# Choice of which field pairs take the one-hot table lookup, and the per-engine event order that follows from it

A Trainium2 kernel in raw Bass, reviewed for correctness before it was run.

## The reference

~~~python
import numpy as np
import jax
import jax.numpy as jnp
def _softmax(x, axis=-1):
    return jax.nn.softmax(x, axis=axis)
def _gelu(x):
    return jax.nn.gelu(x, approximate=True)
def _silu(x):
    return jax.nn.silu(x)
def _sigmoid(x):
    return jax.nn.sigmoid(x)
def _layernorm(x, axis=-1, eps=1e-05):
    m = jnp.mean(x, axis=axis, keepdims=True)
    v = jnp.var(x, axis=axis, keepdims=True)
    return (x - m) / jnp.sqrt(v + eps)
def _scatter_add(tgt, idx, src, axis=0):
    return tgt.at[idx].add(src)
def _segment_sum(src, seg, n):
    return jax.ops.segment_sum(src, seg, n)
kernel_name = 'mk_dlrm_tower_d1_rec_r8_a5b8d8'
def setup_inputs(seed: int=0):
    np.random.seed(seed)
    _w = jnp.asarray
    def _rec_inputs():
        import jax
        import jax.numpy as jnp
        _tk = jax.random.key(seed)
        dense_ctx = jax.random.normal(jax.random.fold_in(_tk, 190), (512, 16), jnp.float32)
        ids = jnp.stack([jax.random.randint(jax.random.fold_in(_tk, 200 + f), (512,), 0, v, jnp.int32) for f, v in enumerate([1250, 1250, 1250, 1000, 12500, 12500, 1000, 1250, 125000, 1000, 1000, 1250, 1250, 1000, 12500, 12500, 1000, 12500, 1000, 125000, 12500, 1000, 1000, 12500, 1000, 12500, 12500, 1000, 1250, 12500, 1000, 12500])], axis=1)
        tbl_0 = 0.05 * jax.random.normal(jax.random.fold_in(_tk, 500 + 0), (1250, 64), jnp.float32)
        tbl_1 = 0.05 * jax.random.normal(jax.random.fold_in(_tk, 500 + 1), (1250, 64), jnp.float32)
        tbl_2 = 0.05 * jax.random.normal(jax.random.fold_in(_tk, 500 + 2), (1250, 64), jnp.float32)
        tbl_3 = 0.05 * jax.random.normal(jax.random.fold_in(_tk, 500 + 3), (1000, 64), jnp.float32)
        tbl_4 = 0.05 * jax.random.normal(jax.random.fold_in(_tk, 500 + 4), (12500, 64), jnp.float32)
        tbl_5 = 0.05 * jax.random.normal(jax.random.fold_in(_tk, 500 + 5), (12500, 64), jnp.float32)
        tbl_6 = 0.05 * jax.random.normal(jax.random.fold_in(_tk, 500 + 6), (1000, 64), jnp.float32)
        tbl_7 = 0.05 * jax.random.normal(jax.random.fold_in(_tk, 500 + 7), (1250, 64), jnp.float32)
        tbl_8 = 0.05 * jax.random.normal(jax.random.fold_in(_tk, 500 + 8), (125000, 64), jnp.float32)
        tbl_9 = 0.05 * jax.random.normal(jax.random.fold_in(_tk, 500 + 9), (1000, 64), jnp.float32)
        tbl_10 = 0.05 * jax.random.normal(jax.random.fold_in(_tk, 500 + 10), (1000, 64), jnp.float32)
        tbl_11 = 0.05 * jax.random.normal(jax.random.fold_in(_tk, 500 + 11), (1250, 64), jnp.float32)
        tbl_12 = 0.05 * jax.random.normal(jax.random.fold_in(_tk, 500 + 12), (1250, 64), jnp.float32)
        tbl_13 = 0.05 * jax.random.normal(jax.random.fold_in(_tk, 500 + 13), (1000, 64), jnp.float32)
        tbl_14 = 0.05 * jax.random.normal(jax.random.fold_in(_tk, 500 + 14), (12500, 64), jnp.float32)
        tbl_15 = 0.05 * jax.random.normal(jax.random.fold_in(_tk, 500 + 15), (12500, 64), jnp.float32)
        tbl_16 = 0.05 * jax.random.normal(jax.random.fold_in(_tk, 500 + 16), (1000, 64), jnp.float32)
        tbl_17 = 0.05 * jax.random.normal(jax.random.fold_in(_tk, 500 + 17), (12500, 64), jnp.float32)
        tbl_18 = 0.05 * jax.random.normal(jax.random.fold_in(_tk, 500 + 18), (1000, 64), jnp.float32)
        tbl_19 = 0.05 * jax.random.normal(jax.random.fold_in(_tk, 500 + 19), (125000, 64), jnp.float32)
        tbl_20 = 0.05 * jax.random.normal(jax.random.fold_in(_tk, 500 + 20), (12500, 64), jnp.float32)
        tbl_21 = 0.05 * jax.random.normal(jax.random.fold_in(_tk, 500 + 21), (1000, 64), jnp.float32)
        tbl_22 = 0.05 * jax.random.normal(jax.random.fold_in(_tk, 500 + 22), (1000, 64), jnp.float32)
        tbl_23 = 0.05 * jax.random.normal(jax.random.fold_in(_tk, 500 + 23), (12500, 64), jnp.float32)
        tbl_24 = 0.05 * jax.random.normal(jax.random.fold_in(_tk, 500 + 24), (1000, 64), jnp.float32)
        tbl_25 = 0.05 * jax.random.normal(jax.random.fold_in(_tk, 500 + 25), (12500, 64), jnp.float32)
        tbl_26 = 0.05 * jax.random.normal(jax.random.fold_in(_tk, 500 + 26), (12500, 64), jnp.float32)
        tbl_27 = 0.05 * jax.random.normal(jax.random.fold_in(_tk, 500 + 27), (1000, 64), jnp.float32)
        tbl_28 = 0.05 * jax.random.normal(jax.random.fold_in(_tk, 500 + 28), (1250, 64), jnp.float32)
        tbl_29 = 0.05 * jax.random.normal(jax.random.fold_in(_tk, 500 + 29), (12500, 64), jnp.float32)
        tbl_30 = 0.05 * jax.random.normal(jax.random.fold_in(_tk, 500 + 30), (1000, 64), jnp.float32)
        tbl_31 = 0.05 * jax.random.normal(jax.random.fold_in(_tk, 500 + 31), (12500, 64), jnp.float32)
        _rk = jax.random.fold_in(_tk, 7)
        W_top1 = 0.0441942 * jax.random.normal(jax.random.fold_in(_tk, 801), (512, 512), jnp.float32)
        W_top2 = 0.0441942 * jax.random.normal(jax.random.fold_in(_tk, 802), (512, 256), jnp.float32)
        W_top3 = 0.0625 * jax.random.normal(jax.random.fold_in(_tk, 803), (256, 1), jnp.float32)
        b_top1 = jnp.zeros((512,), jnp.float32)
        b_top2 = jnp.zeros((256,), jnp.float32)
        return (dense_ctx, ids, tbl_0, tbl_1, tbl_2, tbl_3, tbl_4, tbl_5, tbl_6, tbl_7, tbl_8, tbl_9, tbl_10, tbl_11, tbl_12, tbl_13, tbl_14, tbl_15, tbl_16, tbl_17, tbl_18, tbl_19, tbl_20, tbl_21, tbl_22, tbl_23, tbl_24, tbl_25, tbl_26, tbl_27, tbl_28, tbl_29, tbl_30, tbl_31, W_top1, b_top1, W_top2, b_top2, W_top3)
    dense_ctx, ids, tbl_0, tbl_1, tbl_2, tbl_3, tbl_4, tbl_5, tbl_6, tbl_7, tbl_8, tbl_9, tbl_10, tbl_11, tbl_12, tbl_13, tbl_14, tbl_15, tbl_16, tbl_17, tbl_18, tbl_19, tbl_20, tbl_21, tbl_22, tbl_23, tbl_24, tbl_25, tbl_26, tbl_27, tbl_28, tbl_29, tbl_30, tbl_31, W_top1, b_top1, W_top2, b_top2, W_top3 = _rec_inputs()
    def _L0_rec_setup():
        import jax, jax.numpy as jnp
        import numpy as np
        B = 256
        NUM_FIELDS = 32
        EMBED = 64
        P = NUM_FIELDS * (NUM_FIELDS - 1) // 2
        _ROW, _COL = np.triu_indices(NUM_FIELDS, k=1)
        ROW_IDX = jnp.asarray(_ROW, dtype=jnp.int32)
        COL_IDX = jnp.asarray(_COL, dtype=jnp.int32)
        key = jax.random.key(seed)
        k1, k2 = jax.random.split(key)
        emb_inputs = jax.random.normal(k1, (B, NUM_FIELDS, EMBED), dtype=jnp.float32)
        fan_in = P * EMBED
        fan_out = EMBED
        std = float(np.sqrt(2.0 / (fan_in + fan_out)))
        kernel = jax.random.normal(k2, (EMBED, P, EMBED), dtype=jnp.float32) * std
        return {'emb_inputs': emb_inputs, 'kernel': kernel}
    _L0_rec_all = _L0_rec_setup()
    _L0_rec_in = {k: v for k, v in _L0_rec_all.items() if k in ('kernel',)}
    del _L0_rec_all
    return {'dense_ctx': dense_ctx, 'ids': ids, 'tbl_0': tbl_0, 'tbl_1': tbl_1, 'tbl_2': tbl_2, 'tbl_3': tbl_3, 'tbl_4': tbl_4, 'tbl_5': tbl_5, 'tbl_6': tbl_6, 'tbl_7': tbl_7, 'tbl_8': tbl_8, 'tbl_9': tbl_9, 'tbl_10': tbl_10, 'tbl_11': tbl_11, 'tbl_12': tbl_12, 'tbl_13': tbl_13, 'tbl_14': tbl_14, 'tbl_15': tbl_15, 'tbl_16': tbl_16, 'tbl_17': tbl_17, 'tbl_18': tbl_18, 'tbl_19': tbl_19, 'tbl_20': tbl_20, 'tbl_21': tbl_21, 'tbl_22': tbl_22, 'tbl_23': tbl_23, 'tbl_24': tbl_24, 'tbl_25': tbl_25, 'tbl_26': tbl_26, 'tbl_27': tbl_27, 'tbl_28': tbl_28, 'tbl_29': tbl_29, 'tbl_30': tbl_30, 'tbl_31': tbl_31, 'W_top1': W_top1, 'b_top1': b_top1, 'W_top2': W_top2, 'b_top2': b_top2, 'W_top3': W_top3, 'L0_rec_kernel': _L0_rec_in['kernel']}
def reference(dense_ctx, ids, tbl_0, tbl_1, tbl_2, tbl_3, tbl_4, tbl_5, tbl_6, tbl_7, tbl_8, tbl_9, tbl_10, tbl_11, tbl_12, tbl_13, tbl_14, tbl_15, tbl_16, tbl_17, tbl_18, tbl_19, tbl_20, tbl_21, tbl_22, tbl_23, tbl_24, tbl_25, tbl_26, tbl_27, tbl_28, tbl_29, tbl_30, tbl_31, W_top1, b_top1, W_top2, b_top2, W_top3, L0_rec_kernel):
    import jax
    import jax.numpy as jnp
    def _L0_rec_ref(emb_inputs, kernel):
        import jax, jax.numpy as jnp
        import numpy as np
        B = 256
        NUM_FIELDS = 32
        EMBED = 64
        P = NUM_FIELDS * (NUM_FIELDS - 1) // 2
        _ROW, _COL = np.triu_indices(NUM_FIELDS, k=1)
        ROW_IDX = jnp.asarray(_ROW, dtype=jnp.int32)
        COL_IDX = jnp.asarray(_COL, dtype=jnp.int32)
        p = emb_inputs[:, ROW_IDX]
        q = emb_inputs[:, COL_IDX]
        return jnp.einsum('bne,hne,bnh->bn', p, kernel, q)
    e = jnp.stack([tbl_0[ids[:, 0]], tbl_1[ids[:, 1]], tbl_2[ids[:, 2]], tbl_3[ids[:, 3]], tbl_4[ids[:, 4]], tbl_5[ids[:, 5]], tbl_6[ids[:, 6]], tbl_7[ids[:, 7]], tbl_8[ids[:, 8]], tbl_9[ids[:, 9]], tbl_10[ids[:, 10]], tbl_11[ids[:, 11]], tbl_12[ids[:, 12]], tbl_13[ids[:, 13]], tbl_14[ids[:, 14]], tbl_15[ids[:, 15]], tbl_16[ids[:, 16]], tbl_17[ids[:, 17]], tbl_18[ids[:, 18]], tbl_19[ids[:, 19]], tbl_20[ids[:, 20]], tbl_21[ids[:, 21]], tbl_22[ids[:, 22]], tbl_23[ids[:, 23]], tbl_24[ids[:, 24]], tbl_25[ids[:, 25]], tbl_26[ids[:, 26]], tbl_27[ids[:, 27]], tbl_28[ids[:, 28]], tbl_29[ids[:, 29]], tbl_30[ids[:, 30]], tbl_31[ids[:, 31]]], axis=1)
    z = _L0_rec_ref(e, L0_rec_kernel)
    z = z.reshape(z.shape[0], -1)
    h = jnp.concatenate([z, dense_ctx], axis=1)
    h = jnp.maximum(h @ W_top1 + b_top1, 0.0)
    h = jnp.maximum(h @ W_top2 + b_top2, 0.0)
    y = h @ W_top3
    return y
_drawn_inputs = setup_inputs
def setup_inputs(seed=0):
    import zlib
    import numpy as np
    out = dict(_drawn_inputs(seed))
    spreads = {'b_top1': (0.0, 0.1), 'b_top2': (0.0, 0.1)}
    factors = {'tbl_0': 8.0,
     'tbl_1': 8.0,
     'tbl_2': 8.0,
     'tbl_3': 8.0,
     'tbl_4': 8.0,
     'tbl_5': 8.0,
     'tbl_6': 8.0,
     'tbl_7': 8.0,
     'tbl_8': 8.0,
     'tbl_9': 8.0,
     'tbl_10': 8.0,
     'tbl_11': 8.0,
     'tbl_12': 8.0,
     'tbl_13': 8.0,
     'tbl_14': 8.0,
     'tbl_15': 8.0,
     'tbl_16': 8.0,
     'tbl_17': 8.0,
     'tbl_18': 8.0,
     'tbl_19': 8.0,
     'tbl_20': 8.0,
     'tbl_21': 8.0,
     'tbl_22': 8.0,
     'tbl_23': 8.0,
     'tbl_24': 8.0,
     'tbl_25': 8.0,
     'tbl_26': 8.0,
     'tbl_27': 8.0,
     'tbl_28': 8.0,
     'tbl_29': 8.0,
     'tbl_30': 8.0,
     'tbl_31': 8.0,
     'L0_rec_kernel': 8.0}
    for name, (base, spread) in spreads.items():
        noise = np.random.default_rng([zlib.crc32(name.encode()), seed]).standard_normal(out[name].shape)
        drawn = base * np.exp(spread * noise) if base else spread * noise
        out[name] = jnp.asarray(drawn.astype(out[name].dtype))
    for name, factor in factors.items():
        out[name] = (out[name] * factor).astype(out[name].dtype)
    return out
~~~

## The kernel before

This version passed the check below.

~~~python
from contextlib import ExitStack
import numpy as np
import concourse.bass as bass
from concourse import mybir
F32 = mybir.dt.float32
F32R = mybir.dt.float32r
BF16 = mybir.dt.bfloat16
I32 = mybir.dt.int32
I16 = mybir.dt.int16
ALU = mybir.AluOpType
ACT = mybir.ActivationFunctionType
P = 128
FIELDS = 32
EMBED = 64
BATCH = 512
BT = BATCH // P
NK = FIELDS // 2
DENSE = 16
HID1, HID2 = 512, 256
M1, M2 = HID1 // P, HID2 // P
GROUPS = [(k, j) for k in range(NK) for j in range(k + 1)]
GROUP_C = [[2 * k, 2 * k + 1] if j < k else [2 * k + 1] for k, j in GROUPS]
TILES = [(g, i, c, GROUPS[g][1]) for g, cs in enumerate(GROUP_C) for i, c in enumerate(cs)]
FIRST_TILE = [next(t for t, x in enumerate(TILES) if x[0] == g) for g in range(len(GROUPS))]
NT = len(TILES)
GROUP_END = [sum(k + 1 for k in range(n + 1)) for n in range(NK)]
CHUNK = 16
BLOCKS = CHUNK // 2
NQ = NT // CHUNK
CC = BLOCKS * P
ZT = 64
NZ = NT // ZT
BATCH_T = 4
LOOKED_UP = [0, 3]
GATHERED = [k for k in range(NK) if k not in LOOKED_UP]
TP = 125
PARTS = 3
E_SLOTS, X_SLOTS, R_SLOTS, H_SLOTS, S_SLOTS, T_SLOTS, P_SLOTS = 4, 2, 3, 2, 5, 3, 7
O_SLOTS = 6
SUM_LAG = 2
Z_LAG = 2
X_LEAD = 13
def z_row(t, i):
    return t // ZT, 32 * (t % BATCH_T) + 2 * ((t % ZT) // BATCH_T) + i
def tile_fields(t):
    _, _, c, j = TILES[t]
    return [(2 * j, c), (2 * j + 1, c)]
def turn(k):
    return 0 if k == 0 else max((k - 1) ** 2, k * k - X_LEAD)
def split_turn(q):
    return q - 10 if q < 2 else 2 * q - 3 if q < S_SLOTS else CHUNK * (q - S_SLOTS + 1) + 2
def dlrm_tower(nc, dense_z, ids, ids_up, row_ids, tables, k_tiles, w1, w2, w3, b1, b2, out):
    rows = {f: tables[f].shape[0] // TP for k in LOOKED_UP for f in (2 * k, 2 * k + 1)}
    max_rows = max(rows.values())
    assert all(rows[f] * TP == tables[f].shape[0] for f in rows)
    lookups = {k: [(i, r) for r in range(max_rows) for i in range(2) if r < rows[2 * k + i]] for k in LOOKED_UP}
    first_lookup = {k: sum(len(lookups[n]) for n in LOOKED_UP if n < k) for k in LOOKED_UP}
    ctx = ExitStack()
    with ctx:
        def sb(name, shape, dt=F32):
            return ctx.enter_context(nc.sbuf_tensor(name, shape, dt))
        def ps(name, shape):
            return ctx.enter_context(nc.psum_tensor(name, shape, F32))
        def sem(name):
            return ctx.enter_context(nc.semaphore(name))
        ids_sb = sb("ids_sb", [P, BT, FIELDS], I32)
        emb = sb("emb", [P, E_SLOTS, BT, 2 * EMBED])
        table = sb("table", [TP, 2, max_rows * EMBED])
        parts = sb("parts", [TP, PARTS, 2, max_rows * EMBED], BF16)
        one_hot = sb("one_hot", [TP, O_SLOTS, BATCH], BF16)
        ids_short = sb("ids_short", [TP, len(rows), BATCH], I16)
        row_ids_sb = sb("row_ids_sb", [TP, len(rows), max_rows])
        ident = sb("ident", [P, P])
        ones_at = sb("ones_at", [P, 62])
        feat = sb("feat", [P, NK, BATCH])
        feat_hi = sb("feat_hi", [P, X_SLOTS, BATCH], F32R)
        feat_lo = sb("feat_lo", [P, X_SLOTS, BATCH], F32R)
        x_hi = sb("x_hi", [P, X_SLOTS, 2, BATCH], F32R)
        x_lo = sb("x_lo", [P, X_SLOTS, 2, BATCH], F32R)
        k_raw = sb("k_raw", [P, R_SLOTS, CC])
        k_hi = sb("k_hi", [P, H_SLOTS, CC], F32R)
        k_lo = sb("k_lo", [P, H_SLOTS, CC], F32R)
        k_st = sb("k_st", [P, S_SLOTS, 2, CC], F32R)
        prod = sb("prod", [P, P_SLOTS, 2, BATCH])
        z_sb = sb("z_sb", [P, NZ, BATCH])
        w1_sb = sb("w1_sb", [P, NZ, HID1])
        ids_wide = w1_sb[:].bitcast(I32)
        w2_sb = sb("w2_sb", [P, M1, HID2])
        w3_sb = sb("w3_sb", [P, M2])
        b1_sb = sb("b1_sb", [P, M1])
        b2_sb = sb("b2_sb", [P, M2])
        h1_sb = prod[:, 0:2, :, :].rearrange("p a b n -> p (a b) n")
        h2_sb = prod[:, 2, :, :]
        y_sb = sb("y_sb", [1, BATCH])
        t_ps = ps("t_ps", [P, T_SLOTS, 2, BATCH])
        z_ps = ps("z_ps", [P, BATCH])
        f_ps = ps("f_ps", [P, BATCH])
        ids_loaded = sem("ids_loaded")
        consts_made = sem("consts_made")
        zeroed = sem("zeroed")
        ids_wide_loaded = sem("ids_wide_loaded")
        ids_short_made = sem("ids_short_made")
        tables_loaded = sem("tables_loaded")
        part1_made = sem("part1_made")
        rest_made = sem("rest_made")
        part2_made = sem("part2_made")
        part3_made = sem("part3_made")
        one_hot_made = sem("one_hot_made")
        one_hot_used = sem("one_hot_used")
        gathered = [sem(f"gathered{i}") for i in range(E_SLOTS)]
        f_transposed = sem("f_transposed")
        f_copied = sem("f_copied")
        fl_made = sem("fl_made")
        xh_placed = sem("xh_placed")
        xl_placed = [sem(f"xl_placed{i}") for i in range(X_SLOTS)]
        k_loaded = [sem(f"k_loaded{i}") for i in range(R_SLOTS)]
        kh_made = sem("kh_made")
        kh_placed = sem("kh_placed")
        kl_made = sem("kl_made")
        kl_placed = [sem(f"kl_placed{i}") for i in range(S_SLOTS)]
        t_made = sem("t_made")
        p_made = sem("p_made")
        summed = sem("summed")
        z_made = sem("z_made")
        w_loaded = sem("w_loaded")
        h1_summed = sem("h1_summed")
        h1_made = sem("h1_made")
        h2_summed = sem("h2_summed")
        h2_made = sem("h2_made")
        y_summed = sem("y_summed")
        y_made = sem("y_made")
        y_stored = sem("y_stored")
        W_DMAS = 2 * NZ + 4
        def tiles_gone(eng, t):
            if t > 0:
                eng.wait_ge(t_made, TILES[t - 1][0] + 1)
        def x_slot_free(eng, k):
            if k >= X_SLOTS:
                eng.wait_ge(t_made, GROUP_END[k - X_SLOTS])
        block = ctx.enter_context(nc.Block())
        @block.sync
        def _(sp):
            sp.dma_start(ids_sb[:], ids.rearrange("(t p) f -> p t f", p=P)).then_inc(ids_loaded, 16)
            sp.dma_start(ids_wide, ids_up.broadcast_to([P, len(rows), BATCH])).then_inc(ids_wide_loaded, 16)
            sp.dma_start(row_ids_sb[:], row_ids).then_inc(ids_wide_loaded, 16)
            def load_tables(k):
                if k != LOOKED_UP[0]:
                    sp.wait_ge(part3_made, LOOKED_UP.index(k))
                for i in range(2):
                    f = 2 * k + i
                    sp.dma_start(table[:, i, 0:rows[f] * EMBED],
                                 tables[f].rearrange("(p r) e -> p (r e)", p=TP)).then_inc(tables_loaded, 16)
            def load_k(q):
                if q >= R_SLOTS:
                    sp.wait_ge(kl_made, q - R_SLOTS + 1)
                    sp.wait_ge(kh_placed, 2 * (q - R_SLOTS + 1))
                sp.dma_start(k_raw[:, q % R_SLOTS, :], k_tiles[q]).then_inc(k_loaded[q % R_SLOTS], 16)
            def place_k_lo(q):
                sp.wait_ge(kl_made, q + 1)
                tiles_gone(sp, CHUNK * (q - S_SLOTS + 1))
                s, r = q % S_SLOTS, q % H_SLOTS
                for side, to, of in ((0, slice(64, 128), slice(0, 64)), (1, slice(0, 64), slice(64, 128))):
                    sp.dma_start(k_st[to, s, side, :].bitcast(F32),
                                 k_lo[of, r, :].bitcast(F32)).then_inc(kl_placed[s], 16)
            def place_x_lo(k):
                sp.wait_ge(fl_made, k + 1)
                x_slot_free(sp, k)
                s = k % X_SLOTS
                for i in range(2):
                    for to in (slice(0, 64), slice(64, 128)):
                        sp.dma_start(x_lo[to, s, i, :].bitcast(F32),
                                     feat_lo[64 * i:64 * i + 64, s, :].bitcast(F32)).then_inc(xl_placed[s], 16)
            weights = [(to[:, n, :], of[:, n, :]) for n in range(NZ) for to, of in ((z_sb, dense_z), (w1_sb, w1))]
            weights += [(w2_sb[:], w2), (w3_sb[:], w3), (b1_sb[:], b1), (b2_sb[:], b2)]
            def load_weights():
                if len(weights) == 2 * NZ + 4:
                    sp.wait_ge(ids_short_made, len(LOOKED_UP))
                for to, of in weights[:2]:
                    sp.dma_start(to, of).then_inc(w_loaded, 16)
                del weights[:2]
            events = [(turn(k) + (2 if k > 7 else 0), 2, place_x_lo, k) for k in range(NK)]
            events += [(split_turn(q) + 3, 1, place_k_lo, q) for q in range(NQ)]
            events += [(-110 if k == LOOKED_UP[0] else -90, 0, load_tables, k) for k in LOOKED_UP]
            events += [(-100 if q < R_SLOTS else split_turn(q - R_SLOTS) + 4, 0, load_k, q) for q in range(NQ)]
            for _, _, step, n in sorted(events, key=lambda x: (x[0], x[1], x[3])):
                step(n)
                if step is place_x_lo:
                    load_weights()
            sp.wait_ge(y_made, 1)
            sp.dma_start(out.rearrange("b o -> o b"), y_sb[:]).then_inc(y_stored, 16)
            sp.wait_ge(y_stored, 16)
        @block.gpsimd
        def _(pool):
            pool.wait_ge(zeroed, 1)
            nc.gpsimd.affine_select(out=ident[:], in_=ident[:], compare_op=ALU.not_equal, fill=1.0,
                                    base=0, pattern=[[-1, P]], channel_multiplier=1).then_inc(consts_made, 1)
            pool.wait_ge(ids_loaded, 16)
            for n, k in enumerate(GATHERED):
                if n >= E_SLOTS:
                    pool.wait_ge(f_transposed, GATHERED[n - E_SLOTS] + 1)
                for i in range(2):
                    for t in range(BT):
                        f = 2 * k + i
                        pool.indirect_dma_start(
                            emb[:, n % E_SLOTS, t, EMBED * i:EMBED * (i + 1)], None, tables[f],
                            bass.IndirectOffsetOnAxis(ap=ids_sb[:, t, f:f + 1], axis=0),
                        ).then_inc(gathered[n % E_SLOTS], 16)
        @block.scalar
        def _(act):
            def split_x(k):
                s = k % X_SLOTS
                act.wait_ge(f_transposed, k + 1)
                if k >= X_SLOTS:
                    act.wait_ge(fl_made, k - X_SLOTS + 1)
                nc.scalar.activation(feat_hi[:, s, :], f_ps[:], ACT.Copy).then_inc(f_copied, 1)
                nc.scalar.activation(feat[:, k, :], f_ps[:], ACT.Copy).then_inc(f_copied, 1)
                x_slot_free(act, k)
                for i in range(2):
                    for to in (slice(0, 64), slice(64, 128)):
                        nc.scalar.activation(x_hi[to, s, i, :], f_ps[64 * i:64 * i + 64, :],
                                             ACT.Copy).then_inc(xh_placed, 1)
            def split_k(q):
                raw = k_raw[:, q % R_SLOTS, :]
                act.wait_ge(k_loaded[q % R_SLOTS], 16 * (q // R_SLOTS + 1))
                if q >= H_SLOTS:
                    act.wait_ge(kl_made, q - H_SLOTS + 1)
                nc.scalar.activation(k_hi[:, q % H_SLOTS, :], raw, ACT.Copy).then_inc(kh_made, 1)
                tiles_gone(act, CHUNK * (q - S_SLOTS + 1))
                for side, at in ((0, slice(0, 64)), (1, slice(64, 128))):
                    nc.scalar.activation(k_st[at, q % S_SLOTS, side, :], raw[at, :],
                                         ACT.Copy).then_inc(kh_placed, 1)
            def split_tables(k):
                n = LOOKED_UP.index(k)
                act.wait_ge(tables_loaded, 32 * (n + 1))
                if n > 0:
                    act.wait_ge(f_transposed, LOOKED_UP[n - 1] + 1)
                for i in range(2):
                    w = rows[2 * k + i] * EMBED
                    nc.scalar.activation(parts[:, 0, i, 0:w], table[:, i, 0:w], ACT.Copy).then_inc(part1_made, 1)
                for i in range(2):
                    w = rows[2 * k + i] * EMBED
                    act.wait_ge(rest_made, 2 * n + i + 1)
                    nc.scalar.activation(parts[:, 1, i, 0:w], table[:, i, 0:w], ACT.Copy).then_inc(part2_made, 1)
            events = [(turn(k), 1, split_x, k) for k in range(NK)]
            events += [(-20 if k == LOOKED_UP[0] else 0, 2, split_tables, k) for k in LOOKED_UP]
            events += [(split_turn(q), 0, split_k, q) for q in range(NQ)]
            for _, _, step, n in sorted(events, key=lambda x: (x[0], x[1], x[3])):
                step(n)
            act.wait_ge(w_loaded, 16 * W_DMAS)
            for m in range(0, M1, 2):
                act.wait_ge(h1_summed, m + 1)
                nc.scalar.activation(h1_sb[:, m, :], t_ps[:, m // 2, m % 2, :], ACT.Relu,
                                     bias=b1_sb[:, m:m + 1]).then_inc(h1_made, 1)
            act.wait_ge(h2_summed, 1)
            nc.scalar.activation(h2_sb[:, 0, :], t_ps[:, 2, 0, :], ACT.Relu,
                                 bias=b2_sb[:, 0:1]).then_inc(h2_made, 1)
            act.wait_ge(y_summed, 1)
            nc.scalar.activation(y_sb[:], f_ps[0:1, :], ACT.Copy).then_inc(y_made, 1)
        @block.vector
        def _(dve):
            nc.vector.memset(ident[:], 0.0).then_inc(zeroed, 1)
            nc.vector.memset(ones_at[:], 0.0).then_inc(zeroed, 1)
            dve.wait_ge(zeroed, 2)
            nc.vector.memset(ones_at[0:64, 30:31], 1.0).then_inc(consts_made, 1)
            nc.vector.memset(ones_at[64:128, 31:32], 1.0).then_inc(consts_made, 1)
            def rest_of_x(k):
                s = k % X_SLOTS
                dve.wait_ge(f_copied, 2 * (k + 1))
                if k >= X_SLOTS:
                    dve.wait_ge(xl_placed[s], 64 * (k // X_SLOTS))
                nc.vector.tensor_tensor(feat_lo[:, s, :], feat[:, k, :], feat_hi[:, s, :].bitcast(F32),
                                        ALU.subtract).then_inc(fl_made, 1)
            def rest_of_k(q):
                s = q % H_SLOTS
                dve.wait_ge(kh_made, q + 1)
                if q >= H_SLOTS:
                    n = q - H_SLOTS
                    dve.wait_ge(kl_placed[n % S_SLOTS], 32 * (n // S_SLOTS + 1))
                nc.vector.tensor_tensor(k_lo[:, s, :], k_raw[:, q % R_SLOTS, :], k_hi[:, s, :].bitcast(F32),
                                        ALU.subtract).then_inc(kl_made, 1)
            def make_one_hot(k, count):
                for n in range(first_lookup[k], first_lookup[k] + len(lookups[k]))[count]:
                    i, r = lookups[k][n - first_lookup[k]]
                    at = 2 * LOOKED_UP.index(k) + i
                    if n >= O_SLOTS:
                        dve.wait_ge(one_hot_used, n - O_SLOTS + 1)
                    nc.vector.tensor_scalar(one_hot[:, n % O_SLOTS, :], ids_short[:, at, :],
                                            row_ids_sb[:, at, r:r + 1], None,
                                            ALU.is_equal).then_inc(one_hot_made, 1)
            def begin_lookup(k):
                n = LOOKED_UP.index(k)
                dve.wait_ge(ids_wide_loaded, 32)
                nc.vector.tensor_copy(ids_short[:, 2 * n:2 * n + 2, :],
                                      ids_wide[0:TP, 2 * n:2 * n + 2, :]).then_inc(ids_short_made, 1)
                for i in range(2):
                    w = rows[2 * k + i] * EMBED
                    dve.wait_ge(part1_made, 2 * n + i + 1)
                    nc.vector.tensor_tensor(table[:, i, 0:w], table[:, i, 0:w], parts[:, 0, i, 0:w],
                                            ALU.subtract).then_inc(rest_made, 1)
                dve.wait_ge(ids_short_made, n + 1)
                make_one_hot(k, slice(0, 4))
                for i in range(2):
                    w = rows[2 * k + i] * EMBED
                    dve.wait_ge(part2_made, 2 * n + i + 1)
                    last = nc.vector.tensor_tensor(parts[:, 2, i, 0:w], table[:, i, 0:w], parts[:, 1, i, 0:w],
                                                   ALU.subtract)
                last.then_inc(part3_made, 1)
                make_one_hot(k, slice(4, O_SLOTS))
            def end_lookup(k):
                make_one_hot(k, slice(O_SLOTS, None))
            def make_z(n):
                dve.wait_ge(summed, ZT // BATCH_T * (n + 1))
                if n == 0:
                    dve.wait_ge(w_loaded, 16 * W_DMAS)
                nc.vector.tensor_tensor(z_sb[:, n, :], z_ps[:], z_sb[:, n, :],
                                        ALU.add).then_inc(z_made, 1)
            events = [(turn(k) + (2 if k > 7 else 0), 1, rest_of_x, k) for k in range(NK)]
            events += [(split_turn(q) + 2, 0, rest_of_k, q) for q in range(NQ)]
            events += [(ZT * (n + 1) + 4, 2, make_z, n) for n in range(NZ)]
            for k in LOOKED_UP:
                events.append((-20 if k == LOOKED_UP[0] else 0, 2, begin_lookup, k))
                events.append((-19 if k == LOOKED_UP[0] else turn(k), 0, end_lookup, k))
            events.sort(key=lambda x: (x[0], x[1], x[3]))
            for g, (k, j) in enumerate(GROUPS):
                while events and events[0][0] <= FIRST_TILE[g]:
                    _, _, step, n = events.pop(0)
                    step(n)
                dve.wait_ge(t_made, g + 1)
                if g >= P_SLOTS:
                    last = FIRST_TILE[g - P_SLOTS + 1] - 1
                    dve.wait_ge(summed, last // BATCH_T + 1)
                n = len(GROUP_C[g])
                nc.vector.tensor_tensor(
                    prod[:, g % P_SLOTS, 0:n, :], t_ps[:, g % T_SLOTS, 0:n, :],
                    feat[:, j:j + 1, :].broadcast_to([P, n, BATCH]), ALU.mult).then_inc(p_made, 1)
            for _, _, step, n in events:
                step(n)
            for m in range(1, M1, 2):
                dve.wait_ge(h1_summed, m + 1)
                nc.vector.tensor_scalar(h1_sb[:, m, :], t_ps[:, m // 2, m % 2, :], b1_sb[:, m:m + 1], 0.0,
                                        ALU.add, ALU.max).then_inc(h1_made, 1)
            dve.wait_ge(h2_summed, 2)
            nc.vector.tensor_scalar(h2_sb[:, 1, :], t_ps[:, 2, 1, :], b2_sb[:, 1:2], 0.0,
                                    ALU.add, ALU.max).then_inc(h2_made, 1)
        @block.tensor
        def _(pe):
            def look_up_fields(k):
                pe.wait_ge(part3_made, LOOKED_UP.index(k) + 1)
                if k > 0:
                    pe.wait_ge(xh_placed, 4 * k)
                done = first_lookup[k]
                for r in range(max_rows):
                    pair = [i for i, row in lookups[k] if row == r]
                    pe.wait_ge(one_hot_made, done + len(pair))
                    for part in range(PARTS):
                        for at, i in enumerate(pair):
                            last = nc.tensor.matmul(
                                f_ps[EMBED * i:EMBED * (i + 1), :], parts[:, part, i, EMBED * r:EMBED * (r + 1)],
                                one_hot[:, (done + at) % O_SLOTS, :], start=(r == 0 and part == 0),
                                stop=(r == rows[2 * k + i] - 1 and part == PARTS - 1),
                                tile_position=(0, EMBED * i))
                            if part == PARTS - 1:
                                last.then_inc(one_hot_used, 1)
                    done += len(pair)
                pe.wait_ge(one_hot_used, done)
                pe.sem_inc(f_transposed, 1)
            def transpose_fields(k):
                n = GATHERED.index(k)
                if n == 0:
                    pe.wait_ge(consts_made, 3)
                pe.wait_ge(gathered[n % E_SLOTS], 128 * (n // E_SLOTS + 1))
                if k > 0:
                    pe.wait_ge(xh_placed, 4 * k)
                for t in range(BT):
                    last = nc.tensor.transpose(f_ps[:, P * t:P * (t + 1)], emb[:, n % E_SLOTS, t, :],
                                               ident[:])
                last.then_inc(f_transposed, 1)
            def contract(g):
                k, j = GROUPS[g]
                if j == 0:
                    pe.wait_ge(xh_placed, 4 * (k + 1))
                    pe.wait_ge(xl_placed[k % X_SLOTS], 64 * (k // X_SLOTS + 1))
                if g >= T_SLOTS:
                    pe.wait_ge(p_made, g - T_SLOTS + 1)
                for i, c in enumerate(GROUP_C[g]):
                    t = FIRST_TILE[g] + i
                    q = t // CHUNK
                    if t % CHUNK == 0:
                        pe.wait_ge(kh_placed, 2 * (q + 1))
                        pe.wait_ge(kl_placed[q % S_SLOTS], 32 * (q // S_SLOTS + 1))
                    b = t % CHUNK // 2
                    weights = k_st[:, q % S_SLOTS, t % 2, P * b:P * (b + 1)]
                    nc.tensor.matmul(t_ps[:, g % T_SLOTS, i, :], weights, x_hi[:, k % X_SLOTS, c % 2, :],
                                     start=True, stop=False)
                    last = nc.tensor.matmul(t_ps[:, g % T_SLOTS, i, :], weights, x_lo[:, k % X_SLOTS, c % 2, :],
                                            start=False, stop=True)
                last.then_inc(t_made, 1)
            def sum_batch(m):
                t0 = BATCH_T * m
                n, at = t0 // ZT, t0 % ZT // BATCH_T
                pe.wait_ge(p_made, TILES[t0 + BATCH_T - 1][0] + 1)
                if at == 0 and n > 0:
                    pe.wait_ge(z_made, n)
                for t in range(t0, t0 + BATCH_T):
                    g, i, _, _ = TILES[t]
                    a = 32 * (t % BATCH_T)
                    last = nc.tensor.matmul(z_ps[a:a + 32, :], ones_at[:, 30 - 2 * at:62 - 2 * at],
                                            prod[:, g % P_SLOTS, i, :], start=(at == 0),
                                            stop=(at == ZT // BATCH_T - 1), tile_position=(0, a))
                last.then_inc(summed, 1)
            turns = [(turn(k), k) for k in range(NK)]
            m = 0
            for g in range(len(GROUPS)):
                while turns and turns[0][0] <= FIRST_TILE[g]:
                    k = turns.pop(0)[1]
                    (look_up_fields if k in LOOKED_UP else transpose_fields)(k)
                contract(g)
                while m < NT // BATCH_T and (TILES[BATCH_T * (m + 1) - 1][0]
                                             <= g - SUM_LAG - Z_LAG * (m * BATCH_T % ZT == 0)):
                    sum_batch(m)
                    m += 1
            while BATCH_T * m < NT:
                sum_batch(m)
                m += 1
            pe.wait_ge(w_loaded, 16 * W_DMAS)
            pe.wait_ge(p_made, len(GROUPS))
            for n in range(NZ):
                pe.wait_ge(z_made, n + 1)
                for i in range(M1):
                    last = nc.tensor.matmul(t_ps[:, i // 2, i % 2, :], w1_sb[:, n, P * i:P * (i + 1)],
                                            z_sb[:, n, :], start=(n == 0), stop=(n == NZ - 1))
                    if n == NZ - 1:
                        last.then_inc(h1_summed, 1)
            pe.wait_ge(h1_made, M1)
            for m in range(M2):
                for i in range(M1):
                    last = nc.tensor.matmul(t_ps[:, 2, m, :], w2_sb[:, i, P * m:P * (m + 1)], h1_sb[:, i, :],
                                            start=(i == 0), stop=(i == M1 - 1))
                last.then_inc(h2_summed, 1)
            pe.wait_ge(h2_made, M2)
            for m in range(M2):
                last = nc.tensor.matmul(f_ps[0:1, :], w3_sb[:, m:m + 1], h2_sb[:, m, :],
                                        start=(m == 0), stop=(m == M2 - 1))
            last.then_inc(y_summed, 1)
def kernel(**inputs):
    import concourse.bacc as bacc
    from concourse.bass_utils import run_bass_kernel_spmd
    pair_at = {rc: n for n, rc in enumerate(zip(*np.triu_indices(FIELDS, k=1)))}
    k_in = np.asarray(inputs["L0_rec_kernel"])
    w1_in = np.asarray(inputs["W_top1"])
    dense_in = np.asarray(inputs["dense_ctx"])
    n_pairs = k_in.shape[1]
    k_tiles = np.zeros((NQ, 2, EMBED, BLOCKS, 2, EMBED), k_in.dtype)
    w1 = np.zeros((P, NZ, HID1), w1_in.dtype)
    dense_z = np.zeros((P, NZ, BATCH), dense_in.dtype)
    free = 0
    for t in range(NT):
        for i, rc in enumerate(tile_fields(t)):
            n, row = z_row(t, i)
            if rc in pair_at:
                k_tiles[t // CHUNK, t % 2, :, t % CHUNK // 2, i, :] = k_in[:, pair_at[rc], :]
                w1[row, n] = w1_in[pair_at[rc]]
            else:
                w1[row, n] = w1_in[n_pairs + free]
                dense_z[row, n] = dense_in[:, free]
                free += 1
    looked_up = [2 * k + i for k in LOOKED_UP for i in range(2)]
    rows = [inputs[f"tbl_{f}"].shape[0] // TP for f in looked_up]
    row_ids = np.zeros((TP, len(rows), max(rows)), np.float32)
    for n, r in enumerate(rows):
        row_ids[:, n, :r] = np.arange(TP * r).reshape(TP, r)
    arrays = {
        "dense_z": dense_z,
        "ids": np.ascontiguousarray(inputs["ids"]),
        "ids_up": np.ascontiguousarray(np.asarray(inputs["ids"])[:, looked_up].T)[None],
        "row_ids": row_ids,
        **{f"tbl_{f}": np.ascontiguousarray(inputs[f"tbl_{f}"]) for f in range(FIELDS)},
        "k_tiles": k_tiles.reshape(NQ, P, CC),
        "w1": w1,
        "w2": np.ascontiguousarray(np.asarray(inputs["W_top2"]).reshape(M1, P, HID2).transpose(1, 0, 2)),
        "w3": np.ascontiguousarray(np.asarray(inputs["W_top3"]).reshape(M2, P).T),
        "b1": np.ascontiguousarray(np.asarray(inputs["b_top1"]).reshape(M1, P).T),
        "b2": np.ascontiguousarray(np.asarray(inputs["b_top2"]).reshape(M2, P).T),
    }
    nc = bacc.Bacc("TRN2", target_bir_lowering=False, num_devices=1)
    ap = {n: nc.dram_tensor(n, a.shape, mybir.dt.from_np(a.dtype), kind="ExternalInput").ap()
          for n, a in arrays.items()}
    y = nc.dram_tensor("y", (BATCH, 1), F32, kind="ExternalOutput").ap()
    dlrm_tower(nc, ap["dense_z"], ap["ids"], ap["ids_up"], ap["row_ids"], [ap[f"tbl_{f}"] for f in range(FIELDS)], ap["k_tiles"],
               ap["w1"], ap["w2"], ap["w3"], ap["b1"], ap["b2"], y)
    return run_bass_kernel_spmd(nc, [arrays], core_ids=[0]).results[0]["y"]
~~~

## The change

Field pair 1 (tables 2 and 3, of 1250 and 1000 rows) replaces pair 3 as the second pair looked up by one-hot matmuls on TensorE. Pair 3 goes back to the indirect gathers on the GpSimd queue. Both looked-up pairs then sit at the start of the kernel, so the first gathered pair is pair 2 and the gather queue gains time before its rows are needed. The table split, the one-hot slots and the schedule are all derived from `LOOKED_UP`, so only the list changes.

~~~diff
--- before.py
+++ after.py
@@ -30,9 +30,9 @@
 CC = BLOCKS * P
 ZT = 64
 NZ = NT // ZT
 BATCH_T = 4
-LOOKED_UP = [0, 3]
+LOOKED_UP = [0, 1]
 GATHERED = [k for k in range(NK) if k not in LOOKED_UP]
 TP = 125
 PARTS = 3
 E_SLOTS, X_SLOTS, R_SLOTS, H_SLOTS, S_SLOTS, T_SLOTS, P_SLOTS = 4, 2, 3, 2, 5, 3, 7
~~~

## The check

The check is the build for the chip, then a run in the instruction-level simulator with its race detector on. The run must end, and the outputs must be finite and agree with the reference within bounds. The ways it can end:

A. it passes
B. a data race: two accesses to the same memory (SBUF, PSUM or DRAM) that nothing orders, a PSUM bank conflict among them
C. a semaphore race: a wait that different increments can meet, or an increment or clear that is not ordered with a wait and can change what the wait sees
D. deadlock or hang: instructions wait on each other for ever, whether the build finds the cycle, the simulator stops, or the run times out
E. NaN or inf turns up in an output or on the way
F. wrong values: finite, but they differ from the reference by more than the check allows
G. a read of memory that was never written or still holds another tile's data, or an access out of bounds
H. the build refuses the kernel: no space, an operand or instruction that the hardware rules do not allow, or a check of the builder such as low-precision accumulation
I. the chip stops the program with an error

## The review, before the run

**Shapes and space.** Tables 2 and 3 have 1250 and 1000 rows, so `rows` is 10 and 8 with TP = 125, and the divisibility assert holds. `max_rows` stays 10 and `len(rows)` stays 4, so every SBUF and PSUM tensor keeps its size. Host packing of `ids_up` and `row_ids` follows the list. Nothing here should stop the build.

**Counts.** Pair 0 has 20 lookups (n = 0..19) and pair 1 has 18 (n = 20..37), so `first_lookup` is {0: 0, 1: 20}. `GATHERED` is [2..15], and the pool's wait on `GATHERED[n - E_SLOTS] + 1` is consistent with it. Totals match; order is the open question.

**Turns.** `turn(0)` = 0, `turn(1)` = max(0, -12) = 0, and `turn(3)` was 4. The second lookup's preparation is placed at fixed key 0, priority 2. Its consumers used to sit at turn 4 and now sit at turn 0, with lower priority numbers that sort earlier.

**ScalarE order** under the key `(x[0], x[1], x[3])`:
- split_tables(0) at -20, then split_k(0) at -10 and split_k(1) at -9.
- split_x(0) at (0,1,0), split_x(1) at (0,1,1), split_tables(1) at (0,2,1).

split_x(1) begins with `act.wait_ge(f_transposed, k + 1)`, that is 2. The second increment comes from PE's `look_up_fields(1)`, run before contract(0) because both turns are 0. That call first waits for `part3_made` >= 2, made by DVE's begin_lookup(1). That in turn waits for `part1_made` >= 3, which only split_tables(1) raises, and split_tables(1) is behind split_x(1) on the same engine. This is a closed cycle.

**VectorE order** after rest_of_k(0) and rest_of_k(1) at -8 and -7:
- end_lookup(1) at (0,0,1), then rest_of_x(0) and rest_of_x(1) at priority 1, then begin_lookup(1) at (0,2,1).

end_lookup(1) therefore precedes begin_lookup(1). Its first one-hot is n = 26, and `dve.wait_ge(one_hot_used, n - O_SLOTS + 1)` asks for 21. Pair 0 supplies exactly 20. The 21st needs look_up_fields(1), hence `part3_made` = 2, hence begin_lookup(1) behind this wait. This is a second cycle. rest_of_x(1) ahead of begin_lookup(1) is a third, since it needs `f_copied` >= 4 from split_x(1).

**Could something else fail first?** end_lookup(1) would read `ids_short[:, 2:4, :]` before its copy wrote it, but the wait for 21 sits before the first such read, so that read never issues.

On SP, load_tables(1) waits for `part3_made` >= 1. That is reached during pair 0, after the last reads of `table`, as in the passing version. SP then stops in place_x_lo(0) on `fl_made` >= 1, because rest_of_x(0) is behind the blocked end_lookup(1).

PE finishes look_up_fields(0) and stops at `part3_made` >= 2. The pool issues gathers for pairs 2..5 into four separate slots and then waits for `f_transposed` >= 3.

**Found safe up to the stop.**
- `f_ps` is written only by look_up_fields(0) and then read by split_x(0) after `f_transposed` = 1; look_up_fields(1) issues no matmul.
- `w1_sb`, which holds `ids_wide`, is not overwritten: load_weights is never reached.
- The six `one_hot` slots for n = 0..19 are recycled by `one_hot_used` as before.
- `k_raw`, `k_hi`, `k_lo` and `k_st` events are unchanged by the list.
- Numerics are the same three-part bf16 split and never come into play.

**Least trusted place.** The event lists that hard-code `-20 if k == LOOKED_UP[0] else 0` with priority 2 for split_tables and begin_lookup. They assume the second looked-up pair's turn is later than 0. Pair 1's turn is 0, so each consumer sorts ahead of its producer on an in-order engine.

Chances: A 1%, B 1%, C 1%, D 94%, E 0.5%, F 0.5%, G 1%, H 0.5%, I 0.5%.

Forecast: D

## The result

The version deadlocked.

~~~text
DeadlockException: Deadlock detected!
simulate(): machine quiescent with 23 timeline(s) still parked — deadlock:
  core 0 I-1563: parked on SemWait { wait: SyncWait { sync_type: semaphore, id: 109, ant_name: Some("part3_made"), wait_mode: sem_ge_imm, wait_value: Some(2), wait_reg: None }, receive_overhead_ns: 12 }
  core 0 I-376: parked on SemWait { wait: SyncWait { sync_type: semaphore, id: 116, ant_name: Some("f_transposed"), wait_mode: sem_ge_imm, wait_value: Some(3), wait_reg: None }, receive_overhead_ns: 8 }
  core 0 I-649: parked on SemWait { wait: SyncWait { sync_type: semaphore, id: 116, ant_name: Some("f_transposed"), wait_mode: sem_ge_imm, wait_value: Some(2), wait_reg: None }, receive_overhead_ns: 8 }
  core 0 I-650: parked on DeviceAcquire { device: Engine { engine: Activation, component: WAIT_STAGE }, role: OTHER, parts: DeviceParts { mask: 65535, mode: 0 } }
  core 0 I-651: parked on DeviceAcquire { device: Engine { engine: Activation, component: WAIT_STAGE }, role: OTHER, parts: DeviceParts { mask: 65535, mode: 0 } }
  core 0 I-652: parked on DeviceAcquire { device: Engine { engine: Activation, component: WAIT_STAGE }, role: OTHER, parts: DeviceParts { mask: 65535, mode: 0 } }
  core 0 I-653: parked on DeviceAcquire { device: Engine { engine: Activation, component: WAIT_STAGE }, role: OTHER, parts: DeviceParts { mask: 65535, mode: 0 } }
  core 0 I-654: parked on DeviceAcquire { device: Engine { engine: Activation, component: WAIT_STAGE }, role: OTHER, parts: DeviceParts { mask: 65535, mode: 0 } }
  core 0 I-656: parked on DeviceAcquire { device: Engine { engine: Activation, component: WAIT_STAGE }, role: OTHER, parts: DeviceParts { mask: 65535, mode: 0 } }
  core 0 I-76: parked on SemWait { wait: SyncWait { sync_type: semaphore, id: 118, ant_name: Some("fl_made"), wait_mode: sem_ge_imm, wait_value: Some(1), wait_reg: None }, receive_overhead_ns: 0 }
  core 0 I-936: parked on SemWait { wait: SyncWait { sync_type: semaphore, id: 111, ant_name: Some("one_hot_used"), wait_mode: sem_ge_imm, wait_value: Some(21), wait_reg: None }, receive_overhead_ns: 7 }
  core 0 I-938: parked on DeviceAcquire { device: Engine { engine: DVE, component: WAIT_STAGE }, role: OTHER, parts: DeviceParts { mask: 65535, mode: 0 } }
  core 0 I-940: parked on DeviceAcquire { device: Engine { engine: DVE, component: WAIT_STAGE }, role: OTHER, parts: DeviceParts { mask: 65535, mode: 0 } }
  core 0 I-942: parked on DeviceAcquire { device: Engine { engine: DVE, component: WAIT_STAGE }, role: OTHER, parts: DeviceParts { mask: 65535, mode: 0 } }
[cut]
~~~

## The repair

A later version passed the same check. Against the failing version:

~~~diff
--- before.py
+++ after.py
@@ -35,8 +35,7 @@
 GATHERED = [k for k in range(NK) if k not in LOOKED_UP]
 TP = 125
 PARTS = 3
-E_SLOTS, X_SLOTS, R_SLOTS, H_SLOTS, S_SLOTS, T_SLOTS, P_SLOTS = 4, 2, 3, 2, 5, 3, 7
-O_SLOTS = 6
+E_SLOTS, X_SLOTS, R_SLOTS, H_SLOTS, S_SLOTS, T_SLOTS, P_SLOTS = 4, 2, 3, 2, 5, 3, 8
 SUM_LAG = 2
 Z_LAG = 2
 X_LEAD = 13
@@ -48,7 +47,7 @@
 def turn(k):
     return 0 if k == 0 else max((k - 1) ** 2, k * k - X_LEAD)
 def split_turn(q):
-    return q - 10 if q < 2 else 2 * q - 3 if q < S_SLOTS else CHUNK * (q - S_SLOTS + 1) + 2
+    return 7 * q - 16 if q < 2 else 2 * q - 3 if q < S_SLOTS else CHUNK * (q - S_SLOTS + 1) + 2
 def dlrm_tower(nc, dense_z, ids, ids_up, row_ids, tables, k_tiles, w1, w2, w3, b1, b2, out):
     rows = {f: tables[f].shape[0] // TP for k in LOOKED_UP for f in (2 * k, 2 * k + 1)}
     max_rows = max(rows.values())
@@ -65,9 +64,7 @@
             return ctx.enter_context(nc.semaphore(name))
         ids_sb = sb("ids_sb", [P, BT, FIELDS], I32)
         emb = sb("emb", [P, E_SLOTS, BT, 2 * EMBED])
-        table = sb("table", [TP, 2, max_rows * EMBED])
-        parts = sb("parts", [TP, PARTS, 2, max_rows * EMBED], BF16)
-        one_hot = sb("one_hot", [TP, O_SLOTS, BATCH], BF16)
+        parts = [sb(f"parts{n}", [TP, PARTS, 2, max_rows * EMBED], BF16) for n in range(len(LOOKED_UP))]
         ids_short = sb("ids_short", [TP, len(rows), BATCH], I16)
         row_ids_sb = sb("row_ids_sb", [TP, len(rows), max_rows])
         ident = sb("ident", [P, P])
@@ -82,6 +79,10 @@
         k_lo = sb("k_lo", [P, H_SLOTS, CC], F32R)
         k_st = sb("k_st", [P, S_SLOTS, 2, CC], F32R)
         prod = sb("prod", [P, P_SLOTS, 2, BATCH])
+        table = prod[0:TP, P_SLOTS - 3:P_SLOTS, :, :].rearrange("p a b n -> p (a b n)")[
+            :, 0:len(rows) * max_rows * EMBED].rearrange("p (n i w) -> p n i w", i=2, w=max_rows * EMBED)
+        one_hot = [feat[0:TP, NK - max_rows:NK, :].bitcast(BF16).rearrange("p a (b n) -> p (a b) n", b=2),
+                   prod[0:TP, 0:max_rows // 2, :, :].bitcast(BF16).rearrange("p a c (b n) -> p (a c b) n", b=2)]
         z_sb = sb("z_sb", [P, NZ, BATCH])
         w1_sb = sb("w1_sb", [P, NZ, HID1])
         ids_wide = w1_sb[:].bitcast(I32)
@@ -100,13 +101,12 @@
         zeroed = sem("zeroed")
         ids_wide_loaded = sem("ids_wide_loaded")
         ids_short_made = sem("ids_short_made")
-        tables_loaded = sem("tables_loaded")
+        tables_loaded = [sem(f"tables_loaded{i}") for i in range(len(LOOKED_UP))]
         part1_made = sem("part1_made")
         rest_made = sem("rest_made")
         part2_made = sem("part2_made")
         part3_made = sem("part3_made")
         one_hot_made = sem("one_hot_made")
-        one_hot_used = sem("one_hot_used")
         gathered = [sem(f"gathered{i}") for i in range(E_SLOTS)]
         f_transposed = sem("f_transposed")
         f_copied = sem("f_copied")
@@ -144,12 +144,10 @@
             sp.dma_start(ids_wide, ids_up.broadcast_to([P, len(rows), BATCH])).then_inc(ids_wide_loaded, 16)
             sp.dma_start(row_ids_sb[:], row_ids).then_inc(ids_wide_loaded, 16)
             def load_tables(k):
-                if k != LOOKED_UP[0]:
-                    sp.wait_ge(part3_made, LOOKED_UP.index(k))
                 for i in range(2):
                     f = 2 * k + i
-                    sp.dma_start(table[:, i, 0:rows[f] * EMBED],
-                                 tables[f].rearrange("(p r) e -> p (r e)", p=TP)).then_inc(tables_loaded, 16)
+                    sp.dma_start(table[:, LOOKED_UP.index(k), i, 0:rows[f] * EMBED],
+                                 tables[f].rearrange("(p r) e -> p (r e)", p=TP)).then_inc(tables_loaded[LOOKED_UP.index(k)], 16)
             def load_k(q):
                 if q >= R_SLOTS:
                     sp.wait_ge(kl_made, q - R_SLOTS + 1)
@@ -180,7 +178,7 @@
                 del weights[:2]
             events = [(turn(k) + (2 if k > 7 else 0), 2, place_x_lo, k) for k in range(NK)]
             events += [(split_turn(q) + 3, 1, place_k_lo, q) for q in range(NQ)]
-            events += [(-110 if k == LOOKED_UP[0] else -90, 0, load_tables, k) for k in LOOKED_UP]
+            events += [(-110, 0, load_tables, k) for k in LOOKED_UP]
             events += [(-100 if q < R_SLOTS else split_turn(q - R_SLOTS) + 4, 0, load_k, q) for q in range(NQ)]
             for _, _, step, n in sorted(events, key=lambda x: (x[0], x[1], x[3])):
                 step(n)
@@ -231,18 +229,16 @@
                                          ACT.Copy).then_inc(kh_placed, 1)
             def split_tables(k):
                 n = LOOKED_UP.index(k)
-                act.wait_ge(tables_loaded, 32 * (n + 1))
-                if n > 0:
-                    act.wait_ge(f_transposed, LOOKED_UP[n - 1] + 1)
+                act.wait_ge(tables_loaded[n], 32)
                 for i in range(2):
                     w = rows[2 * k + i] * EMBED
-                    nc.scalar.activation(parts[:, 0, i, 0:w], table[:, i, 0:w], ACT.Copy).then_inc(part1_made, 1)
+                    nc.scalar.activation(parts[n][:, 0, i, 0:w], table[:, n, i, 0:w], ACT.Copy).then_inc(part1_made, 1)
                 for i in range(2):
                     w = rows[2 * k + i] * EMBED
                     act.wait_ge(rest_made, 2 * n + i + 1)
-                    nc.scalar.activation(parts[:, 1, i, 0:w], table[:, i, 0:w], ACT.Copy).then_inc(part2_made, 1)
+                    nc.scalar.activation(parts[n][:, 1, i, 0:w], table[:, n, i, 0:w], ACT.Copy).then_inc(part2_made, 1)
             events = [(turn(k), 1, split_x, k) for k in range(NK)]
-            events += [(-20 if k == LOOKED_UP[0] else 0, 2, split_tables, k) for k in LOOKED_UP]
+            events += [(8 * n - 20, 0, split_tables, k) for n, k in enumerate(LOOKED_UP)]
             events += [(split_turn(q), 0, split_k, q) for q in range(NQ)]
             for _, _, step, n in sorted(events, key=lambda x: (x[0], x[1], x[3])):
                 step(n)
@@ -279,15 +275,13 @@
                 nc.vector.tensor_tensor(k_lo[:, s, :], k_raw[:, q % R_SLOTS, :], k_hi[:, s, :].bitcast(F32),
                                         ALU.subtract).then_inc(kl_made, 1)
             def make_one_hot(k, count):
-                for n in range(first_lookup[k], first_lookup[k] + len(lookups[k]))[count]:
-                    i, r = lookups[k][n - first_lookup[k]]
+                for n in range(len(lookups[k]))[count]:
+                    i, r = lookups[k][n]
                     at = 2 * LOOKED_UP.index(k) + i
-                    if n >= O_SLOTS:
-                        dve.wait_ge(one_hot_used, n - O_SLOTS + 1)
-                    nc.vector.tensor_scalar(one_hot[:, n % O_SLOTS, :], ids_short[:, at, :],
+                    nc.vector.tensor_scalar(one_hot[LOOKED_UP.index(k)][:, n, :], ids_short[:, at, :],
                                             row_ids_sb[:, at, r:r + 1], None,
                                             ALU.is_equal).then_inc(one_hot_made, 1)
-            def begin_lookup(k):
+            def look_up(k):
                 n = LOOKED_UP.index(k)
                 dve.wait_ge(ids_wide_loaded, 32)
                 nc.vector.tensor_copy(ids_short[:, 2 * n:2 * n + 2, :],
@@ -295,19 +289,17 @@
                 for i in range(2):
                     w = rows[2 * k + i] * EMBED
                     dve.wait_ge(part1_made, 2 * n + i + 1)
-                    nc.vector.tensor_tensor(table[:, i, 0:w], table[:, i, 0:w], parts[:, 0, i, 0:w],
+                    nc.vector.tensor_tensor(table[:, n, i, 0:w], table[:, n, i, 0:w], parts[n][:, 0, i, 0:w],
                                             ALU.subtract).then_inc(rest_made, 1)
                 dve.wait_ge(ids_short_made, n + 1)
-                make_one_hot(k, slice(0, 4))
+                make_one_hot(k, slice(0, 6))
                 for i in range(2):
                     w = rows[2 * k + i] * EMBED
                     dve.wait_ge(part2_made, 2 * n + i + 1)
-                    last = nc.vector.tensor_tensor(parts[:, 2, i, 0:w], table[:, i, 0:w], parts[:, 1, i, 0:w],
+                    last = nc.vector.tensor_tensor(parts[n][:, 2, i, 0:w], table[:, n, i, 0:w], parts[n][:, 1, i, 0:w],
                                                    ALU.subtract)
-                last.then_inc(part3_made, 1)
-                make_one_hot(k, slice(4, O_SLOTS))
-            def end_lookup(k):
-                make_one_hot(k, slice(O_SLOTS, None))
+                    last.then_inc(part3_made, 1)
+                make_one_hot(k, slice(6, None))
             def make_z(n):
                 dve.wait_ge(summed, ZT // BATCH_T * (n + 1))
                 if n == 0:
@@ -317,9 +309,7 @@
             events = [(turn(k) + (2 if k > 7 else 0), 1, rest_of_x, k) for k in range(NK)]
             events += [(split_turn(q) + 2, 0, rest_of_k, q) for q in range(NQ)]
             events += [(ZT * (n + 1) + 4, 2, make_z, n) for n in range(NZ)]
-            for k in LOOKED_UP:
-                events.append((-20 if k == LOOKED_UP[0] else 0, 2, begin_lookup, k))
-                events.append((-19 if k == LOOKED_UP[0] else turn(k), 0, end_lookup, k))
+            events += [(8 * n - 20, 0, look_up, k) for n, k in enumerate(LOOKED_UP)]
             events.sort(key=lambda x: (x[0], x[1], x[3]))
             for g, (k, j) in enumerate(GROUPS):
                 while events and events[0][0] <= FIRST_TILE[g]:
@@ -345,25 +335,20 @@
         @block.tensor
         def _(pe):
             def look_up_fields(k):
-                pe.wait_ge(part3_made, LOOKED_UP.index(k) + 1)
+                n = LOOKED_UP.index(k)
                 if k > 0:
                     pe.wait_ge(xh_placed, 4 * k)
-                done = first_lookup[k]
-                for r in range(max_rows):
-                    pair = [i for i, row in lookups[k] if row == r]
-                    pe.wait_ge(one_hot_made, done + len(pair))
-                    for part in range(PARTS):
-                        for at, i in enumerate(pair):
-                            last = nc.tensor.matmul(
-                                f_ps[EMBED * i:EMBED * (i + 1), :], parts[:, part, i, EMBED * r:EMBED * (r + 1)],
-                                one_hot[:, (done + at) % O_SLOTS, :], start=(r == 0 and part == 0),
-                                stop=(r == rows[2 * k + i] - 1 and part == PARTS - 1),
-                                tile_position=(0, EMBED * i))
-                            if part == PARTS - 1:
-                                last.then_inc(one_hot_used, 1)
-                    done += len(pair)
-                pe.wait_ge(one_hot_used, done)
-                pe.sem_inc(f_transposed, 1)
+                for part, made in enumerate((part1_made, part2_made, part3_made)):
+                    pe.wait_ge(made, 2 * (n + 1))
+                    for at, (i, r) in enumerate(lookups[k]):
+                        if part == 0:
+                            pe.wait_ge(one_hot_made, first_lookup[k] + at + 1)
+                        last = nc.tensor.matmul(
+                            f_ps[EMBED * i:EMBED * (i + 1), :], parts[n][:, part, i, EMBED * r:EMBED * (r + 1)],
+                            one_hot[n][:, at, :], start=(r == 0 and part == 0),
+                            stop=(r == rows[2 * k + i] - 1 and part == PARTS - 1),
+                            tile_position=(0, EMBED * i))
+                last.then_inc(f_transposed, 1)
             def transpose_fields(k):
                 n = GATHERED.index(k)
                 if n == 0:
~~~

## Which parts matter

Each of these was run through the same check:

- only the part of the repair at lines 68 to 103 (from `table = sb("table", [TP, 2, max_rows * EMBED])`) of the failing version: was refused by the build ("IndexError: slice (Some(0), Some(640), None) for dimension 2 is out of range [0, 2] for [125, 2, 2, 640] /   line 491, in kernel: dlrm_tower(nc, ap["dense_z"], ap["ids"], ap["ids_up"], ap["row_ids"], [ap[f"tbl_{f}"] for f in range(FIELDS)], ap["k_tiles"], /   line 143, in dlrm_tower: @block.sync")
- the repair without its part at lines 38 to 51 (from `E_SLOTS, X_SLOTS, R_SLOTS, H_SLOTS, S_SLOTS, T_SLOTS, P_SLOTS = 4, 2, `) of the failing version: passed the check
- the repair without its part at lines 109 to 152 (from `one_hot_used = sem("one_hot_used")`) of the failing version: was refused by the build ("IndexError: slice (Some(0), Some(640), None) for dimension 2 is out of range [0, 2] for [125, 2, 2, 640] /   line 477, in kernel: dlrm_tower(nc, ap["dense_z"], ap["ids"], ap["ids_up"], ap["row_ids"], [ap[f"tbl_{f}"] for f in range(FIELDS)], ap["k_tiles"], /   line 142, in dlrm_tower: @block.sync")

## Why

**The fault.** The list changed to `LOOKED_UP = [0, 1]`, but the event keys were written for a second looked-up pair whose turn comes later than 0. ScalarE uses `events += [(-20 if k == LOOKED_UP[0] else 0, 2, split_tables, k) for k in LOOKED_UP]`. VectorE gives `begin_lookup` the same key and priority 2. Before the change the second pair was 3, and `turn(3)` = max(4, -4) = 4, so its consumers sorted later. Now `turn(1)` = max(0, -12) = 0, and consumers with smaller priority numbers sort first.

**ScalarE and PE.** ScalarE's code order is split_x(0), split_x(1), split_tables(1), from keys (0,1,0), (0,1,1), (0,2,1). split_x(1) waits for `f_transposed` >= 2. PE's code order is look_up_fields(0), look_up_fields(1), contract(0), and look_up_fields(1) starts with `part3_made` >= 2. The second increment of `part3_made` is in begin_lookup(1) on VectorE, after a wait for `part1_made` >= 3. Only split_tables(1), behind split_x(1), raises that count. The circle is closed.

**VectorE.** Its code order is end_lookup(1), rest_of_x(0), rest_of_x(1), begin_lookup(1). end_lookup(1) starts at n = 20 + 6 = 26 and waits for `one_hot_used` >= 21. Pair 0 gives exactly 20, and the next increment needs look_up_fields(1), hence begin_lookup(1) behind this wait. rest_of_x(1) would close a third circle, since it needs `f_copied` >= 4 from split_x(1).

The message shows these waits: `part3_made` 2, `f_transposed` 2 and `one_hot_used` 21. The other two are victims. SP waits for `fl_made` >= 1, because rest_of_x(0) is behind end_lookup(1). The pool waits for `f_transposed` >= 3.

**What removes it.** The new key `8 * n - 20`, for split_tables on ScalarE and for look_up on VectorE, gives -20 and -12. Both producers now precede every split_x and rest_of_x. Merging `begin_lookup` and `end_lookup` into `look_up` puts the `part3_made` increments ahead of all one-hots after the sixth, so the two halves cannot sort the wrong way round. One buffer per one-hot also deletes the `one_hot_used` wait. This is a cure, because the `part1_made` and `part3_made` increments of the second pair now stand ahead of the waits that blocked them, and the `one_hot_used` wait is gone.

Separate `parts` and `table` buffers per pair remove the reuse waits (`f_transposed` in split_tables, `part3_made` in load_tables). By reading, they would not break the ScalarE circle under the old keys. The per-pair `tables_loaded` semaphores follow from loading both pairs at once: a single count of 32 would no longer identify pair 0. The doubled `part3_made` count goes with PE's `2 * (n + 1)`.

**What the runs decide.** The repair without lines 38 to 51 passed, so `P_SLOTS` = 8 and the new `split_turn` are not part of the cure. The other two trials were refused by the build, because the four-dimensional `table` met the old indexing in load_tables. They show that those parts belong together, and nothing about the deadlock.

**Not settled.** No run isolates the key change. By reading, key -5 instead of 0 for split_tables and begin_lookup of the second pair, with the old buffers kept, also puts each producer first: pair 0 alone satisfies the waits through n = 25. That is not run. The tool output is cut, so not all 23 parked timelines are visible.

## On a chip

The kernel would hang on a chip too: its own semaphore waits form circles across in-order engine queues, and nothing else raises those counts. This rests on the code and on the Trainium skill's "Debugging Trainium Hangs", which lists unsatisfiable semaphore waits as a usual cause of kernel hangs; no chip run is shown.

## The review in hindsight

The review was right in both letter and mechanism. The deciding step was computing `turn(1)` = 0 and sorting each engine's events by the full key `(x[0], x[1], x[3])`. That put split_x(1) at (0,1,1) ahead of split_tables(1) at (0,2,1), and end_lookup(1) at (0,0,1) ahead of begin_lookup(1) at (0,2,1).

It then counted pair 0's 20 lookups against the wait for 21. All five semaphore waits visible in the tool's output were named in advance with their values: `part3_made` 2, `f_transposed` 2, `f_transposed` 3, `fl_made` 1 and `one_hot_used` 21.

It also ruled out an earlier read of unwritten `ids_short`, by noting that the wait for 21 stands before that read. No real flaw shows up against the result.

## What to carry to other kernels

When a list or constant feeds a hand-sorted event schedule, recompute every sort key, tie-breaking priority included, and write out each engine's order for the first few turns. Then check that every producer comes before its consumer on the same in-order engine, and that no wait asks for an increment whose maker stands behind it. A fixed key such as `else 0` rests on an assumption about the values it was written for, so recheck it when they change. At a ring boundary, compare the total increments the earlier work supplies with the first wait that the later work issues. Where they fall short, as 20 against 21 here, check that the maker of the missing increment does not depend on anything behind that wait; the passing version had the same 20 against 21 at end_lookup(3), but there begin_lookup(3) came first.
